# Generalising the late one-hot table path to a list of tables, and moving the late table's load and rounding to a later point

A Trainium2 kernel in raw Bass, reviewed for correctness before it was run.

## The reference

~~~python
import numpy as np
import jax
import jax.numpy as jnp
def _softmax(x, axis=-1):
    return jax.nn.softmax(x, axis=axis)
def _gelu(x):
    return jax.nn.gelu(x, approximate=True)
def _silu(x):
    return jax.nn.silu(x)
def _sigmoid(x):
    return jax.nn.sigmoid(x)
def _layernorm(x, axis=-1, eps=1e-05):
    m = jnp.mean(x, axis=axis, keepdims=True)
    v = jnp.var(x, axis=axis, keepdims=True)
    return (x - m) / jnp.sqrt(v + eps)
def _scatter_add(tgt, idx, src, axis=0):
    return tgt.at[idx].add(src)
def _segment_sum(src, seg, n):
    return jax.ops.segment_sum(src, seg, n)
kernel_name = 'mk_dlrm_tower_d1_rec_r8_6c358f'
def setup_inputs(seed: int=0):
    np.random.seed(seed)
    _w = jnp.asarray
    def _rec_inputs():
        import jax
        import jax.numpy as jnp
        _tk = jax.random.key(seed)
        ids = jnp.stack([jax.random.randint(jax.random.fold_in(_tk, 200 + f), (512,), 0, v, jnp.int32) for f, v in enumerate([12500, 1000, 1250, 1250, 1000, 1000, 12500, 1250, 125000, 12500, 12500, 1250, 1000, 1250, 1000, 12500, 1000, 12500, 1250, 1250, 12500, 1250, 1250, 12500, 1250, 1000])], axis=1)
        tbl_0 = 0.05 * jax.random.normal(jax.random.fold_in(_tk, 500 + 0), (12500, 128), jnp.float32)
        tbl_1 = 0.05 * jax.random.normal(jax.random.fold_in(_tk, 500 + 1), (1000, 128), jnp.float32)
        tbl_2 = 0.05 * jax.random.normal(jax.random.fold_in(_tk, 500 + 2), (1250, 128), jnp.float32)
        tbl_3 = 0.05 * jax.random.normal(jax.random.fold_in(_tk, 500 + 3), (1250, 128), jnp.float32)
        tbl_4 = 0.05 * jax.random.normal(jax.random.fold_in(_tk, 500 + 4), (1000, 128), jnp.float32)
        tbl_5 = 0.05 * jax.random.normal(jax.random.fold_in(_tk, 500 + 5), (1000, 128), jnp.float32)
        tbl_6 = 0.05 * jax.random.normal(jax.random.fold_in(_tk, 500 + 6), (12500, 128), jnp.float32)
        tbl_7 = 0.05 * jax.random.normal(jax.random.fold_in(_tk, 500 + 7), (1250, 128), jnp.float32)
        tbl_8 = 0.05 * jax.random.normal(jax.random.fold_in(_tk, 500 + 8), (125000, 128), jnp.float32)
        tbl_9 = 0.05 * jax.random.normal(jax.random.fold_in(_tk, 500 + 9), (12500, 128), jnp.float32)
        tbl_10 = 0.05 * jax.random.normal(jax.random.fold_in(_tk, 500 + 10), (12500, 128), jnp.float32)
        tbl_11 = 0.05 * jax.random.normal(jax.random.fold_in(_tk, 500 + 11), (1250, 128), jnp.float32)
        tbl_12 = 0.05 * jax.random.normal(jax.random.fold_in(_tk, 500 + 12), (1000, 128), jnp.float32)
        tbl_13 = 0.05 * jax.random.normal(jax.random.fold_in(_tk, 500 + 13), (1250, 128), jnp.float32)
        tbl_14 = 0.05 * jax.random.normal(jax.random.fold_in(_tk, 500 + 14), (1000, 128), jnp.float32)
        tbl_15 = 0.05 * jax.random.normal(jax.random.fold_in(_tk, 500 + 15), (12500, 128), jnp.float32)
        tbl_16 = 0.05 * jax.random.normal(jax.random.fold_in(_tk, 500 + 16), (1000, 128), jnp.float32)
        tbl_17 = 0.05 * jax.random.normal(jax.random.fold_in(_tk, 500 + 17), (12500, 128), jnp.float32)
        tbl_18 = 0.05 * jax.random.normal(jax.random.fold_in(_tk, 500 + 18), (1250, 128), jnp.float32)
        tbl_19 = 0.05 * jax.random.normal(jax.random.fold_in(_tk, 500 + 19), (1250, 128), jnp.float32)
        tbl_20 = 0.05 * jax.random.normal(jax.random.fold_in(_tk, 500 + 20), (12500, 128), jnp.float32)
        tbl_21 = 0.05 * jax.random.normal(jax.random.fold_in(_tk, 500 + 21), (1250, 128), jnp.float32)
        tbl_22 = 0.05 * jax.random.normal(jax.random.fold_in(_tk, 500 + 22), (1250, 128), jnp.float32)
        tbl_23 = 0.05 * jax.random.normal(jax.random.fold_in(_tk, 500 + 23), (12500, 128), jnp.float32)
        tbl_24 = 0.05 * jax.random.normal(jax.random.fold_in(_tk, 500 + 24), (1250, 128), jnp.float32)
        tbl_25 = 0.05 * jax.random.normal(jax.random.fold_in(_tk, 500 + 25), (1000, 128), jnp.float32)
        _rk = jax.random.fold_in(_tk, 7)
        r_dense_proj = -0.000520686 + 1.00062 * jax.random.normal(jax.random.fold_in(_rk, 101), (512, 128), jnp.float32)
        W_top1 = 0.0405887 * jax.random.normal(jax.random.fold_in(_tk, 801), (607, 512), jnp.float32)
        W_top2 = 0.0441942 * jax.random.normal(jax.random.fold_in(_tk, 802), (512, 256), jnp.float32)
        W_top3 = 0.0625 * jax.random.normal(jax.random.fold_in(_tk, 803), (256, 1), jnp.float32)
        b_top1 = jnp.zeros((512,), jnp.float32)
        b_top2 = jnp.zeros((256,), jnp.float32)
        return (r_dense_proj, ids, tbl_0, tbl_1, tbl_2, tbl_3, tbl_4, tbl_5, tbl_6, tbl_7, tbl_8, tbl_9, tbl_10, tbl_11, tbl_12, tbl_13, tbl_14, tbl_15, tbl_16, tbl_17, tbl_18, tbl_19, tbl_20, tbl_21, tbl_22, tbl_23, tbl_24, tbl_25, W_top1, b_top1, W_top2, b_top2, W_top3)
    r_dense_proj, ids, tbl_0, tbl_1, tbl_2, tbl_3, tbl_4, tbl_5, tbl_6, tbl_7, tbl_8, tbl_9, tbl_10, tbl_11, tbl_12, tbl_13, tbl_14, tbl_15, tbl_16, tbl_17, tbl_18, tbl_19, tbl_20, tbl_21, tbl_22, tbl_23, tbl_24, tbl_25, W_top1, b_top1, W_top2, b_top2, W_top3 = _rec_inputs()
    def _L0_rec_setup():
        import jax, jax.numpy as jnp
        import numpy as np
        key = jax.random.key(seed)
        k1, k2 = jax.random.split(key)
        B, N_SPARSE, D = (2048, 26, 128)
        dense_proj = jax.random.normal(k1, (B, D), dtype=jnp.float32)
        sparse_embs = jax.random.normal(k2, (B, N_SPARSE, D), dtype=jnp.float32)
        return {'dense_proj': dense_proj, 'sparse_embs': sparse_embs}
    _L0_rec_all = _L0_rec_setup()
    _L0_rec_in = {k: v for k, v in _L0_rec_all.items() if k in ()}
    del _L0_rec_all
    return {'r_dense_proj': r_dense_proj, 'ids': ids, 'tbl_0': tbl_0, 'tbl_1': tbl_1, 'tbl_2': tbl_2, 'tbl_3': tbl_3, 'tbl_4': tbl_4, 'tbl_5': tbl_5, 'tbl_6': tbl_6, 'tbl_7': tbl_7, 'tbl_8': tbl_8, 'tbl_9': tbl_9, 'tbl_10': tbl_10, 'tbl_11': tbl_11, 'tbl_12': tbl_12, 'tbl_13': tbl_13, 'tbl_14': tbl_14, 'tbl_15': tbl_15, 'tbl_16': tbl_16, 'tbl_17': tbl_17, 'tbl_18': tbl_18, 'tbl_19': tbl_19, 'tbl_20': tbl_20, 'tbl_21': tbl_21, 'tbl_22': tbl_22, 'tbl_23': tbl_23, 'tbl_24': tbl_24, 'tbl_25': tbl_25, 'W_top1': W_top1, 'b_top1': b_top1, 'W_top2': W_top2, 'b_top2': b_top2, 'W_top3': W_top3}
def reference(r_dense_proj, ids, tbl_0, tbl_1, tbl_2, tbl_3, tbl_4, tbl_5, tbl_6, tbl_7, tbl_8, tbl_9, tbl_10, tbl_11, tbl_12, tbl_13, tbl_14, tbl_15, tbl_16, tbl_17, tbl_18, tbl_19, tbl_20, tbl_21, tbl_22, tbl_23, tbl_24, tbl_25, W_top1, b_top1, W_top2, b_top2, W_top3):
    import jax
    import jax.numpy as jnp
    def _L0_rec_ref(dense_proj, sparse_embs):
        import jax, jax.numpy as jnp
        import numpy as np
        all_vecs = jnp.concatenate([dense_proj[:, None, :], sparse_embs], axis=1)
        n = all_vecs.shape[1]
        interactions = jnp.einsum('bnd,bmd->bnm', all_vecs, all_vecs)
        rows, cols = np.triu_indices(n, k=1)
        interact_flat = interactions[:, rows, cols]
        return jnp.concatenate([dense_proj, interact_flat], axis=1)
    e = jnp.stack([tbl_0[ids[:, 0]], tbl_1[ids[:, 1]], tbl_2[ids[:, 2]], tbl_3[ids[:, 3]], tbl_4[ids[:, 4]], tbl_5[ids[:, 5]], tbl_6[ids[:, 6]], tbl_7[ids[:, 7]], tbl_8[ids[:, 8]], tbl_9[ids[:, 9]], tbl_10[ids[:, 10]], tbl_11[ids[:, 11]], tbl_12[ids[:, 12]], tbl_13[ids[:, 13]], tbl_14[ids[:, 14]], tbl_15[ids[:, 15]], tbl_16[ids[:, 16]], tbl_17[ids[:, 17]], tbl_18[ids[:, 18]], tbl_19[ids[:, 19]], tbl_20[ids[:, 20]], tbl_21[ids[:, 21]], tbl_22[ids[:, 22]], tbl_23[ids[:, 23]], tbl_24[ids[:, 24]], tbl_25[ids[:, 25]]], axis=1)
    z = _L0_rec_ref(r_dense_proj, e)
    z = z.reshape(z.shape[0], -1)
    h = jnp.concatenate([z, r_dense_proj], axis=1)
    h = jnp.maximum(h @ W_top1 + b_top1, 0.0)
    h = jnp.maximum(h @ W_top2 + b_top2, 0.0)
    y = h @ W_top3
    return y
_drawn_inputs = setup_inputs
def setup_inputs(seed=0):
    import zlib
    import numpy as np
    out = dict(_drawn_inputs(seed))
    spreads = {'b_top1': (0.0, 0.1), 'b_top2': (0.0, 0.1)}
    factors = {}
    for name, (base, spread) in spreads.items():
        noise = np.random.default_rng([zlib.crc32(name.encode()), seed]).standard_normal(out[name].shape)
        drawn = base * np.exp(spread * noise) if base else spread * noise
        out[name] = jnp.asarray(drawn.astype(out[name].dtype))
    for name, factor in factors.items():
        out[name] = (out[name] * factor).astype(out[name].dtype)
    return out
~~~

## The kernel before

This version passed the check below.

~~~python
from contextlib import ExitStack
import concourse.bass as bass
from concourse import mybir
from concourse.alu_op_type import AluOpType as ALU
F32 = mybir.dt.float32
BF16 = mybir.dt.bfloat16
F16 = mybir.dt.float16
F32R = mybir.dt.float32r
U32 = mybir.dt.uint32
ACT = mybir.ActivationFunctionType
P = 128
Q = 32
NQ = P // Q
BANK = 512
PER_BANK = BANK // P
GRAM_PARTS = 4
BUSY = (0, 0, 0, 0, 4, 3)
BUSY_SQUARE = 4
TABS = 4
DMA = 16
HOT = (1, 4, 5, 12, 14, 16, 25)
LATE = 2
LATE_TILES = 3
HOT_ROWS_MAX = 2048
HOT_P = 125
RECT_ROWS = (3, 3, 3, 3, 3, 3, 4, 4)
def build(nc, dense, ids, tables, W1, b1, W2, b2, W3, out):
    B, D = dense.shape
    NF = len(tables)
    NV = NF + 1
    T = B // P
    H1, H2 = W2.shape
    C1, C2 = H1 // P, H2 // P
    CH = C1 // 2
    NPAIR = NV * (NV - 1) // 2
    GB = Q // 2
    assert D == P and W1.shape[0] == 2 * D + NPAIR and sum(RECT_ROWS) == NV - 1 and B == BANK
    NH = len(HOT)
    HK = tables[HOT[0]].shape[0] // HOT_P
    LK = tables[LATE].shape[0] // HOT_P
    rows_on = [HK] * NH + [LK]
    assert all(tables[f].shape[0] == n * HOT_P <= HOT_ROWS_MAX for f, n in zip(HOT + (LATE,), rows_on))
    turned_v = [v for v in range(NV) if v - 1 not in HOT]
    groups = [turned_v[i:min(i + PER_BANK, len(turned_v) - 1)] for i in range(0, len(turned_v) - 1, PER_BANK)]
    groups.append(turned_v[-1:])
    NG = len(groups)
    assert NG == 6 and NG >= NH - 1
    TL = T - LATE_TILES
    late = slice(TL * P, B)
    groups_at = [groups] * TL + [[[v for v in vs if v != LATE + 1] for vs in groups]] * LATE_TILES
    group_of = {v: q for q, vs in enumerate(groups) for v in vs}
    def runs(vs):
        found = []
        for i, v in enumerate(vs):
            if found and found[-1][1] + found[-1][2] == v:
                found[-1][2] += 1
            else:
                found.append([i, v, 1])
        return found
    rects = []
    place = 0
    for i, n in enumerate(RECT_ROWS):
        a0 = sum(RECT_ROWS[:i])
        rects.append((a0, a0 + n, place))
        place += n * (NV - a0 - 1)
    NZ = place
    NR = -(-NZ // P)
    assert NR == 3
    ends = [next((i + 1 for i, x in enumerate(rects[1:]) if x[2] >= (r + 1) * P), len(rects)) for r in range(NR)]
    rects_of = [rects[0 if r == 0 else ends[r - 1]:ends[r]] for r in range(NR)]
    w1_runs = []
    row = D
    for a0, a1, place in rects:
        for a in range(a0, a1):
            k = place + (a - a0) * (NV - a0 - 1) + a - a0
            n = NV - 1 - a
            first = min(n, P - k % P)
            w1_runs += [(row, k, first)] + [(row + first, k + first, n - first)] * (n > first)
            row += n
    with ExitStack() as ctx:
        def sb(name, shape, dt=F32):
            return ctx.enter_context(nc.sbuf_tensor(name, shape, dt))
        def ps(name, shape):
            return ctx.enter_context(nc.psum_tensor(name, shape, F32))
        def sem(name):
            return ctx.enter_context(nc.semaphore(name))
        idx = sb("idx", [P, T, NF], U32)
        hot_ids = sb("hot_ids", [P, NH + 1, T], F16)
        minus_row_relu = sb("minus_row_relu", [P, 1])
        minus_row = sb("minus_row", [P, 2])
        ids_all = sb("ids_all", [P, 2, B], F16)
        onehot = sb("onehot", [P, 2, HK, B], F32R)
        late_onehot = sb("late_onehot", [P, LK, LATE_TILES * P], F32R)
        hot_tab = sb("hot_tab", [HOT_P, TABS, max(HK, LK) * D])
        high = sb("high", [HOT_P, 2, max(HK, LK) * D], F32R)
        low = sb("low", [HOT_P, 2, max(HK, LK) * D], F32R)
        dense_sb = sb("dense_sb", [P, T, D])
        emb = sb("emb", [P, 2, NF, D])
        ident = sb("ident", [P, P])
        ident16 = sb("ident16", [P, P], F16)
        VT = sb("VT", [P, B, NV])
        denseT = sb("denseT", [P, B])
        Z = sb("Z", [P, NV - 1, Q])
        packed = sb("packed", [P, NR * P])
        ZT = sb("ZT", [P, NR, P])
        h1 = sb("h1", [P, C1, P])
        h2 = sb("h2", [P, C2, P])
        y = sb("y", [1, B])
        w1_dense = sb("w1_dense", [P, 2, H1])
        w1_sum = sb("w1_sum", [P, H1])
        w1_pair = sb("w1_pair", [P, NR, H1])
        w2 = sb("w2", [P, C1, H2])
        rows = sb("rows", [C1 + 2 * C2, P])
        cols = sb("cols", [P, C1 + 2 * C2])
        turn_ps = ps("turn_ps", [P, 2, PER_BANK, P])
        gram_ps = ps("gram_ps", [P, 2, BANK])
        h1_ps = ps("h1_ps", [P, 2, PER_BANK, P])
        zt_ps = ps("zt_ps", [P, PER_BANK, P])
        h2_own = ps("h2_own", [P, PER_BANK, P])
        hot_ps = h1_ps
        late_ps = h2_own[:, PER_BANK - LATE_TILES:, :].rearrange("d t b -> d (t b)")
        ids_ps = h2_own
        h2_ps = [zt_ps[:, 0], h2_own[:, 0]]
        y_ps = zt_ps[0:1, 1]
        chunk_ps = [zt_ps[:, 0], h2_own[:, 0], zt_ps[:, 2]]
        ids_in = sem("ids_in")
        hot_in = [sem(f"hot_in{h}") for h in range(NH + 1)]
        dense_in = sem("dense_in")
        rows_in = sem("rows_in")
        w1_dense_in = sem("w1_dense_in")
        w1_pair_in = sem("w1_pair_in")
        w2_in = sem("w2_in")
        gathered = [[sem(f"gathered{i}_{f}") for f in range(NF)] for i in range(2)]
        ident_zero = sem("ident_zero")
        ident_ready = sem("ident_ready")
        ident16_ready = sem("ident16_ready")
        minus_row_ready = sem("minus_row_ready")
        w1_zero = sem("w1_zero")
        psum_zero = sem("psum_zero")
        pad_zero = sem("pad_zero")
        rows_turned = sem("rows_turned")
        cols_ready = sem("cols_ready")
        w1_sum_ready = sem("w1_sum_ready")
        hot_ids_ready = sem("hot_ids_ready")
        ids_spread = sem("ids_spread")
        ids_copied = sem("ids_copied")
        onehot_ready = sem("onehot_ready")
        first_high_ready = sem("first_high_ready")
        high_ready = sem("high_ready")
        low_ready = sem("low_ready")
        picked = sem("picked")
        late_onehot_ready = sem("late_onehot_ready")
        late_picked = sem("late_picked")
        vt_late = sem("vt_late")
        vt_hot = sem("vt_hot")
        turned = sem("turned")
        vt_act = sem("vt_act")
        vt_dve = sem("vt_dve")
        denseT_ready = sem("denseT_ready")
        gram_done = sem("gram_done")
        z_ready = sem("z_ready")
        packed_ready = sem("packed_ready")
        zt_done = sem("zt_done")
        zt_copied = sem("zt_copied")
        h1_done = sem("h1_done")
        h1_act = sem("h1_act")
        h1_dve = sem("h1_dve")
        h2_done = sem("h2_done")
        h2_act = sem("h2_act")
        h2_dve = sem("h2_dve")
        y_done = sem("y_done")
        y_ready = sem("y_ready")
        y_out = sem("y_out")
        def wait_high(eng, h):
            if h == 0:
                eng.wait_ge(first_high_ready, 1)
            else:
                eng.wait_ge(high_ready, h)
        def vt_copies(copy, t, q):
            for i, v, n in runs(groups_at[t][q]):
                src = turn_ps[:, q % 2, i:i + n, :].rearrange("d v b -> d b v")
                last = copy(VT[:, t * P:(t + 1) * P, v:v + n], src)
            return last
        block = ctx.enter_context(nc.Block())
        @block.sync
        def _(sp):
            sp.dma_start(idx[:], ids.rearrange("(t p) f -> p t f", p=P)).then_inc(ids_in, DMA)
            for h, f in enumerate(HOT + (LATE,)):
                if h >= TABS:
                    sp.wait_ge(low_ready, h - TABS + 1)
                sp.dma_start(hot_tab[:, h % TABS, 0:rows_on[h] * D], tables[f].rearrange("(p k) d -> p (k d)", p=HOT_P)
                             ).then_inc(hot_in[h], DMA)
                if h == 0:
                    sp.dma_start(dense_sb[:], dense.rearrange("(t p) d -> p t d", p=P)).then_inc(dense_in, DMA)
                    sp.dma_start(rows[0:C1, :], b1.rearrange("(c p) -> c p", p=P)).then_inc(rows_in, DMA)
                    sp.dma_start(rows[C1:C1 + C2, :], b2.rearrange("(c p) -> c p", p=P)).then_inc(rows_in, DMA)
                    sp.dma_start(rows[C1 + C2:, :], W3.rearrange("(c p) o -> c (p o)", p=P)).then_inc(rows_in, DMA)
            sp.wait_ge(w1_zero, 1)
            for row, k, n in w1_runs:
                sp.dma_start(w1_pair[k % P:k % P + n, k // P, :], W1[row:row + n, :]).then_inc(w1_pair_in, DMA)
            for t in range(T):
                s = slice(t * P, (t + 1) * P)
                sp.wait_ge(y_ready, t + 1)
                sp.dma_start(out[s, :].rearrange("b o -> o b"), y[:, s]).then_inc(y_out, DMA)
            sp.wait_ge(y_out, DMA * T)
        @block.gpsimd
        def _(pool):
            pool.memset(ident[:], 0.0).then_inc(ident_zero, 1)
            pool.wait_ge(ident_zero, 1)
            pool.affine_select(out=ident[:], in_=ident[:], compare_op=ALU.not_equal, fill=1.0, base=0,
                               pattern=[[-1, P]], channel_multiplier=1).then_inc(ident_ready, 1)
            for i, n in enumerate((HK, LK)):
                pool.iota(minus_row[:, i:i + 1], [[0, 1]], base=0, channel_multiplier=-n,
                          allow_small_or_imprecise_dtypes=True).then_inc(minus_row_ready, 1)
            pool.memset(w1_pair[:], 0.0).then_inc(w1_zero, 1)
            pool.wait_ge(ids_in, DMA)
            for t in range(T):
                for v in sum(groups_at[t], [])[1:]:
                    f = v - 1
                    if t >= 2:
                        pool.wait_ge(turned, (t - 2) * NG + group_of[v] + 1)
                    pool.indirect_dma_start(emb[:, t % 2, f, :], None, tables[f],
                                            bass.IndirectOffsetOnAxis(idx[:, t, f:f + 1], 0)
                                            ).then_inc(gathered[t % 2][f], DMA)
        @block.tensor
        def _(pe):
            def spread_ids(h):
                if h == 0:
                    pe.wait_ge(hot_ids_ready, 1)
                    pe.wait_ge(ident16_ready, 1)
                else:
                    pe.wait_ge(ids_copied, h)
                for t in range(T):
                    last = pe.matmul(ids_ps[:, t, :], hot_ids[:, h, t:t + 1].to_broadcast([P, P]), ident16[:],
                                     start=True, stop=True)
                last.then_inc(ids_spread, 1)
            def pick(h):
                pe.wait_ge(hot_in[h], DMA)
                if h >= 2:
                    pe.wait_ge(vt_hot, h - 1)
                acc = hot_ps[:, h % 2].rearrange("d t b -> d (t b)")
                for part in range(2):
                    if part == 0:
                        wait_high(pe, h)
                    else:
                        pe.wait_ge(low_ready, h + 1)
                    for k in range(HK):
                        w = [high, low][part][:, h % 2, k * D:(k + 1) * D]
                        if part == 0:
                            pe.wait_ge(onehot_ready, h * HK + k + 1)
                        last = pe.matmul(acc, w, onehot[0:HOT_P, h % 2, k, :],
                                         start=(part == 0 and k == 0), stop=(part == 1 and k == HK - 1))
                last.then_inc(picked, 1)
            def pick_late():
                pe.wait_ge(zt_copied, NR * (TL - 1) + 2)
                wait_high(pe, NH)
                pe.wait_ge(low_ready, NH + 1)
                pe.wait_ge(late_onehot_ready, 1)
                for part in range(2):
                    for k in range(LK):
                        last = pe.matmul(late_ps, [high, low][part][:, NH % 2, k * D:(k + 1) * D],
                                         late_onehot[0:HOT_P, k, :],
                                         start=(part == 0 and k == 0), stop=(part == 1 and k == LK - 1))
                last.then_inc(late_picked, 1)
            def turn(t, q):
                i = t * NG + q
                if i >= 2:
                    pe.wait_ge([vt_act, vt_dve][q % 2], i // 2)
                for at, v in enumerate(groups_at[t][q]):
                    if v == 0:
                        pe.wait_ge(dense_in, DMA)
                        rows_of = dense_sb[:, t, :]
                    else:
                        pe.wait_ge(gathered[t % 2][v - 1], DMA * (t // 2 + 1))
                        rows_of = emb[:, t % 2, v - 1, :]
                    last = pe.transpose(turn_ps[:, q % 2, at, :], rows_of, ident[:])
                last.then_inc(turned, 1)
            def gram(t, part):
                if part > 0:
                    return gram_part(t, part)
                if t == 0:
                    pe.wait_ge(vt_hot, NH)
                    pe.wait_ge(psum_zero, 1)
                else:
                    pe.wait_ge(z_ready, NR * t)
                if t >= TL:
                    pe.wait_ge(vt_late, 1)
                pe.wait_ge(vt_act, (t + 1) * NG // 2)
                pe.wait_ge(vt_dve, (t + 1) * NG // 2)
                gram_part(t, part)
            def gram_part(t, part):
                for g in range(part * Q // GRAM_PARTS, (part + 1) * Q // GRAM_PARTS):
                    for j in range(NQ):
                        v = VT[:, t * P + j * Q + g, :]
                        c = (g % GB) * NV
                        last = pe.matmul(gram_ps[j * Q:j * Q + NV, g // GB, c:c + NV], v, v,
                                         start=True, stop=True, tile_position=(0, j * Q))
                if part == GRAM_PARTS - 1:
                    last.then_inc(gram_done, 1)
            def keep_busy(n, bank):
                for _ in range(n):
                    pe.matmul(bank, ident[:], ident[:], start=True, stop=True)
            def layer1_dense(t, half):
                if t == 0:
                    pe.wait_ge(w1_sum_ready, 1)
                    pe.wait_ge(vt_hot, NH)
                else:
                    pe.wait_ge(h1_act, CH * t)
                    pe.wait_ge(h1_dve, CH * t)
                pe.wait_ge(denseT_ready, t + 1)
                for o in range(half * CH, (half + 1) * CH):
                    pe.matmul(h1_ps[:, o // CH, o % CH, :], w1_sum[:, o * P:(o + 1) * P],
                              denseT[:, t * P:(t + 1) * P], start=(o % CH == 0), stop=False, skip_group_check=True)
            def turn_pairs(t, r):
                if r == 0:
                    if t == 0:
                        pe.wait_ge(cols_ready, 1)
                    else:
                        pe.wait_ge(y_ready, t)
                if r == 1:
                    if t == 0:
                        pe.wait_ge(ids_copied, NH + 1)
                    else:
                        pe.wait_ge(h2_dve, t)
                if r == 2:
                    pe.wait_ge(pad_zero, 1)
                    pe.wait_ge(zt_copied, NR * t + 1)
                pe.wait_ge(packed_ready, NR * t + r + 1)
                pe.transpose(chunk_ps[r], packed[:, r * P:(r + 1) * P], ident[:]).then_inc(zt_done, 1)
            def layer1_pairs(t, r):
                if t == 0:
                    pe.wait_ge(w1_pair_in, DMA * len(w1_runs))
                pe.wait_ge(zt_copied, NR * t + r + 1)
                for o in range(C1):
                    last = pe.matmul(h1_ps[:, o // CH, o % CH, :], w1_pair[:, r, o * P:(o + 1) * P], ZT[:, r, :],
                                     start=False, stop=(r == NR - 1), skip_group_check=True)
                    if r == NR - 1 and o % CH == CH - 1:
                        last.then_inc(h1_done, 1)
            def layer2(t):
                if t == 0:
                    pe.wait_ge(w2_in, DMA)
                if t == TL - 1:
                    pe.wait_ge(vt_late, 1)
                for k in range(C1):
                    pe.wait_ge([h1_act, h1_dve][k // CH], CH * t + k % CH + 1)
                    for o in range(C2):
                        last = pe.matmul(h2_ps[o], w2[:, k, o * P:(o + 1) * P], h1[:, k, :],
                                         start=(k == 0), stop=(k == C1 - 1))
                last.then_inc(h2_done, 1)
            def layer3(t):
                for k in range(C2):
                    pe.wait_ge([h2_act, h2_dve][k], t + 1)
                    last = pe.matmul(y_ps, cols[:, C1 + C2 + k:C1 + C2 + k + 1], h2[:, k, :],
                                     start=(k == 0), stop=(k == C2 - 1))
                last.then_inc(y_done, 1)
            pe.wait_ge(ident_ready, 1)
            keep_busy(0, zt_ps[:, 2, :])
            spread_ids(0)
            keep_busy(0, zt_ps[:, 2, :])
            for h in range(NH):
                spread_ids(h + 1)
                pick(h)
                if h >= 2:
                    turn(0, h - 2)
                if h == 0:
                    pe.wait_ge(rows_in, 3 * DMA)
                    pe.transpose(zt_ps[:, 0, 0:C1 + 2 * C2], rows[:], ident[0:C1 + 2 * C2, 0:C1 + 2 * C2]
                                 ).then_inc(rows_turned, 1)
            for q in range(NH - 2, NG):
                turn(0, q)
            for t in range(T - 1):
                for part in range(GRAM_PARTS):
                    gram(t, part)
                turn(t + 1, 0)
                layer1_dense(t, 0)
                turn_pairs(t, 0)
                turn(t + 1, 1)
                turn_pairs(t, 1)
                layer1_dense(t, 1)
                layer1_pairs(t, 0)
                turn_pairs(t, 2)
                if t < T - 2:
                    turn(t + 1, 2)
                layer1_pairs(t, 1)
                if t == TL - 1:
                    pick_late()
                layer1_pairs(t, 2)
                if t < T - 2:
                    turn(t + 1, 3)
                    layer2(t)
                    for q in range(4, NG):
                        turn(t + 1, q)
                    layer3(t)
                else:
                    turn(t + 1, 2)
                    layer2(t)
                    layer3(t)
                    for q in range(3, NG - 1):
                        turn(t + 1, q)
            t = T - 1
            layer1_dense(t, 0)
            layer1_dense(t, 1)
            turn(t, NG - 1)
            pe.wait_ge(h2_dve, T - 1)
            keep_busy(2, h2_own[:, 0, :])
            gram(t, 0)
            gram(t, 1)
            gram(t, 2)
            gram(t, 3)
            keep_busy(4, h2_own[:, 0, :])
            turn_pairs(t, 0)
            turn_pairs(t, 1)
            layer1_pairs(t, 0)
            turn_pairs(t, 2)
            layer1_pairs(t, 1)
            layer1_pairs(t, 2)
            layer2(t)
            layer3(t)
        @block.scalar
        def _(act):
            def copy_ids(h):
                act.wait_ge(ids_spread, h + 1)
                if h >= 2:
                    act.wait_ge(onehot_ready, (h - 1) * HK)
                act.activation(ids_all[:, h % 2, :], ids_ps[:].rearrange("p t b -> p (t b)"), ACT.Identity,
                               bias=minus_row[:, h // NH:h // NH + 1]).then_inc(ids_copied, 1)
            def round_high(h):
                act.wait_ge(hot_in[h], DMA)
                if h >= 2:
                    act.wait_ge(picked, h - 1)
                act.copy(high[:, h % 2, 0:rows_on[h] * D], hot_tab[:, h % TABS, 0:rows_on[h] * D]).then_inc(high_ready, 1)
            def copy_picked(h):
                act.wait_ge(picked, h + 1)
                act.copy(VT[:, :, HOT[h] + 1], hot_ps[:, h % 2].rearrange("d t b -> d (t b)")).then_inc(vt_hot, 1)
            def copy_late():
                act.wait_ge(late_picked, 1)
                act.copy(VT[:, late, LATE + 1], late_ps).then_inc(vt_late, 1)
            def copy_turned(t, q):
                act.wait_ge(turned, t * NG + q + 1)
                if q == 0:
                    act.copy(denseT[:, t * P:(t + 1) * P], turn_ps[:, 0, 0, :]).then_inc(denseT_ready, 1)
                vt_copies(act.copy, t, q).then_inc(vt_act, 1)
            def copy_pairs(t, r):
                act.wait_ge(zt_done, NR * t + r + 1)
                if t >= 1:
                    act.wait_ge(h1_done, 2 * t)
                act.copy(ZT[:, r, :], chunk_ps[r]).then_inc(zt_copied, 1)
            def relu1(t):
                act.wait_ge(h1_done, 2 * t + 1)
                if t == 0:
                    act.wait_ge(cols_ready, 1)
                else:
                    act.wait_ge(h2_done, t)
                for o in range(CH):
                    act.activation(h1[:, o, :], h1_ps[:, 0, o, :], ACT.Relu, bias=cols[:, o:o + 1]
                                   ).then_inc(h1_act, 1)
            def relu2(t):
                act.wait_ge(h2_done, t + 1)
                if t >= 1:
                    act.wait_ge(y_done, t)
                act.activation(h2[:, 0, :], h2_ps[0], ACT.Relu, bias=cols[:, C1:C1 + 1]).then_inc(h2_act, 1)
            def copy_y(t):
                act.wait_ge(y_done, t + 1)
                act.copy(y[:, t * P:(t + 1) * P], y_ps).then_inc(y_ready, 1)
            act.wait_ge(minus_row_ready, 2)
            act.activation(minus_row_relu[:], minus_row[:, 0:1], ACT.Relu)
            copy_ids(0)
            for h in range(NH):
                copy_ids(h + 1)
                round_high(h + 1)
                if h == 1:
                    act.dma_start(w1_dense[:, 0, :], W1[0:D, :]).then_inc(w1_dense_in, DMA)
                    act.dma_start(w1_dense[:, 1, :], W1[D + NPAIR:, :]).then_inc(w1_dense_in, DMA)
                    act.dma_start(w2[:], W2.rearrange("(c p) o -> p c o", p=P)).then_inc(w2_in, DMA)
                copy_picked(h)
                if h >= 2 and h % 2 == 0:
                    copy_turned(0, h - 2)
            for q in range(NH - 2 + NH % 2, NG, 2):
                copy_turned(0, q)
            for t in range(T - 1):
                copy_turned(t + 1, 0)
                for r in range(NR):
                    copy_pairs(t, r)
                if t < T - 2:
                    copy_turned(t + 1, 2)
                if t == TL - 1:
                    copy_late()
                relu1(t)
                if t == T - 2:
                    copy_turned(t + 1, 2)
                relu2(t)
                if t < T - 2:
                    copy_turned(t + 1, 4)
                copy_y(t)
                if t == T - 2:
                    copy_turned(t + 1, 4)
            t = T - 1
            for r in range(NR):
                copy_pairs(t, r)
            relu1(t)
            relu2(t)
            copy_y(t)
        @block.vector
        def _(dve):
            def split(h):
                if h >= 2:
                    dve.wait_ge(picked, h - 1)
                dve.wait_ge(ids_copied, h + 1)
                for k in range(HK):
                    dve.tensor_scalar(onehot[:, h % 2, k, :], ids_all[:, h % 2, :], float(k), None,
                                      ALU.is_equal).then_inc(onehot_ready, 1)
                lower(h)
            def lower(h):
                w = slice(0, rows_on[h] * D)
                if h == NH:
                    dve.wait_ge(picked, h - 1)
                wait_high(dve, h)
                dve.tensor_tensor(low[:, h % 2, w], hot_tab[:, h % TABS, w], high[:, h % 2, w].bitcast(F32),
                                  ALU.subtract).then_inc(low_ready, 1)
            def late_onehots():
                dve.wait_ge(ids_copied, NH + 1)
                for k in range(LK):
                    last = dve.tensor_scalar(late_onehot[:, k, :], ids_all[:, NH % 2, late], float(k), None,
                                             ALU.is_equal)
                last.then_inc(late_onehot_ready, 1)
            def copy_turned(t, q):
                dve.wait_ge(turned, t * NG + q + 1)
                vt_copies(dve.tensor_copy, t, q).then_inc(vt_dve, 1)
            def square(t):
                dve.wait_ge(gram_done, t + 1)
                src = gram_ps[:, :, 0:GB * NV].rearrange("p h (g a) -> p a h g", a=NV)
                for r in range(NR):
                    a0, a1 = rects_of[r][0][0], rects_of[r][-1][1]
                    dve.transpose(Z[:, a0:a1, :], src[:, a0:a1]).then_inc(z_ready, 1)
                    dve.wait_ge(z_ready, NR * t + r + 1)
                    if t >= 1:
                        dve.wait_ge(zt_done, NR * t)
                    for a0, a1, place in rects_of[r]:
                        w = NV - 1 - a0
                        dst = packed[:, place:place + (a1 - a0) * w].rearrange("p (a n) -> p a n", n=w)
                        last = dve.tensor_copy(dst, Z[:, a0:a1, a0 + 1:NV])
                    last.then_inc(packed_ready, 1)
            def relu1(t):
                if t >= 1:
                    dve.wait_ge(h2_done, t)
                dve.wait_ge(h1_done, 2 * t + 2)
                for o in range(CH, C1):
                    dve.tensor_scalar(h1[:, o, :], h1_ps[:, 1, o - CH, :], cols[:, o:o + 1], 0.0, ALU.add, ALU.max
                                      ).then_inc(h1_dve, 1)
            def relu2(t):
                dve.wait_ge(h2_done, t + 1)
                if t >= 1:
                    dve.wait_ge(y_done, t)
                dve.tensor_scalar(h2[:, 1, :], h2_ps[1], cols[:, C1 + 1:C1 + 2], 0.0, ALU.add, ALU.max
                                  ).then_inc(h2_dve, 1)
            dve.memset(gram_ps[:], 0.0).then_inc(psum_zero, 1)
            dve.memset(packed[:, NZ:], 0.0).then_inc(pad_zero, 1)
            dve.wait_ge(ident_ready, 1)
            dve.tensor_copy(ident16[:], ident[:]).then_inc(ident16_ready, 1)
            dve.wait_ge(ids_in, DMA)
            for h, f in enumerate(HOT + (LATE,)):
                last = dve.tensor_copy(hot_ids[:, h, :], idx[:, :, f])
            last.then_inc(hot_ids_ready, 1)
            dve.wait_ge(hot_in[0], DMA)
            dve.tensor_copy(high[:, 0, 0:HK * D], hot_tab[:, 0, 0:HK * D]).then_inc(first_high_ready, 1)
            for h in range(NH):
                split(h)
                if h >= 4 and h % 2 == 0:
                    copy_turned(0, h - 3)
                if h == 2:
                    dve.wait_ge(rows_turned, 1)
                    dve.tensor_copy(cols[:], zt_ps[:, 0, 0:C1 + 2 * C2]).then_inc(cols_ready, 1)
            for q in range(NH - 3 | 1, NG, 2):
                copy_turned(0, q)
            dve.wait_ge(w1_dense_in, 2 * DMA)
            dve.tensor_tensor(w1_sum[:], w1_dense[:, 0, :], w1_dense[:, 1, :], ALU.add).then_inc(w1_sum_ready, 1)
            lower(NH)
            for t in range(T - 1):
                if t == TL - 1:
                    late_onehots()
                square(t)
                copy_turned(t + 1, 1)
                relu1(t)
                if t < T - 2:
                    copy_turned(t + 1, 3)
                relu2(t)
                for q in range(5 if t < T - 2 else 3, NG, 2):
                    copy_turned(t + 1, q)
            t = T - 1
            square(t)
            relu1(t)
            relu2(t)
NF_IN = 26
_INS = ["r_dense_proj", "ids"] + [f"tbl_{f}" for f in range(NF_IN)] + ["W_top1", "b_top1", "W_top2", "b_top2", "W_top3"]
def kernel(**inputs):
    import numpy as np
    import concourse.bacc as bacc
    from concourse.bass_utils import run_bass_kernel_spmd
    nc = bacc.Bacc("TRN2", target_bir_lowering=False, num_devices=1)
    arrays, args = {}, []
    for name in _INS:
        a = np.ascontiguousarray(inputs[name])
        dt = U32 if name == "ids" else mybir.dt.from_np(a.dtype)
        arrays[f"in_{name}"] = a
        args.append(nc.dram_tensor(f"in_{name}", a.shape, dt, kind="ExternalInput").ap())
    B = inputs["ids"].shape[0]
    out = nc.dram_tensor("out_y", (B, 1), F32, kind="ExternalOutput").ap()
    dense, ids, tables, top = args[0], args[1], args[2:2 + NF_IN], args[2 + NF_IN:]
    build(nc, dense, ids, tables, *top, out)
    return run_bass_kernel_spmd(nc, [arrays], core_ids=[0]).results[0]["out_y"]
~~~

## The change

The single late table, picked by one-hot matmuls rather than gathered for the last tiles, becomes a list `LATE` of (table, tile count) pairs. Each entry gets its own trip number through `late_at`. The late table's load is queued behind the W1 rows, and its rounding to `high` moves after the hot loop, so neither holds up the start. The late product takes the bank `h2_own` from column 0, so an entry could cover all four tiles. The list still holds one entry, table 2 over three tiles.

~~~diff
--- before.py
+++ after.py
@@ -18,10 +18,9 @@
 BUSY_SQUARE = 4
 TABS = 4
 DMA = 16
 HOT = (1, 4, 5, 12, 14, 16, 25)
-LATE = 2
-LATE_TILES = 3
+LATE = ((2,3),)
 HOT_ROWS_MAX = 2048
 HOT_P = 125
 RECT_ROWS = (3, 3, 3, 3, 3, 3, 4, 4)
 def build(nc, dense, ids, tables, W1, b1, W2, b2, W3, out):
@@ -36,19 +35,22 @@
     GB = Q // 2
     assert D == P and W1.shape[0] == 2 * D + NPAIR and sum(RECT_ROWS) == NV - 1 and B == BANK
     NH = len(HOT)
     HK = tables[HOT[0]].shape[0] // HOT_P
-    LK = tables[LATE].shape[0] // HOT_P
-    rows_on = [HK] * NH + [LK]
-    assert all(tables[f].shape[0] == n * HOT_P <= HOT_ROWS_MAX for f, n in zip(HOT + (LATE,), rows_on))
+    LATE_FS = tuple(f for f, _ in LATE)
+    LK = tables[LATE_FS[0]].shape[0] // HOT_P
+    NL = len(LATE)
+    rows_on = [HK] * NH + [LK] * NL
+    assert all(tables[f].shape[0] == n * HOT_P <= HOT_ROWS_MAX for f, n in zip(HOT + LATE_FS, rows_on))
     turned_v = [v for v in range(NV) if v - 1 not in HOT]
     groups = [turned_v[i:min(i + PER_BANK, len(turned_v) - 1)] for i in range(0, len(turned_v) - 1, PER_BANK)]
     groups.append(turned_v[-1:])
     NG = len(groups)
     assert NG == 6 and NG >= NH - 1
-    TL = T - LATE_TILES
-    late = slice(TL * P, B)
-    groups_at = [groups] * TL + [[[v for v in vs if v != LATE + 1] for vs in groups]] * LATE_TILES
+    late_at = {T - n - 1: (i, f, n) for i, (f, n) in enumerate(LATE)}
+    assert sorted(late_at) == list(range(NL)) == [i for i, _, _ in late_at.values()]
+    groups_at = [[[v for v in vs if all(v != f + 1 or t < T - n for f, n in LATE)] for vs in groups]
+                 for t in range(T)]
     group_of = {v: q for q, vs in enumerate(groups) for v in vs}
     def runs(vs):
         found = []
         for i, v in enumerate(vs):
@@ -84,14 +86,14 @@
             return ctx.enter_context(nc.psum_tensor(name, shape, F32))
         def sem(name):
             return ctx.enter_context(nc.semaphore(name))
         idx = sb("idx", [P, T, NF], U32)
-        hot_ids = sb("hot_ids", [P, NH + 1, T], F16)
+        hot_ids = sb("hot_ids", [P, NH + NL, T], F16)
         minus_row_relu = sb("minus_row_relu", [P, 1])
         minus_row = sb("minus_row", [P, 2])
         ids_all = sb("ids_all", [P, 2, B], F16)
         onehot = sb("onehot", [P, 2, HK, B], F32R)
-        late_onehot = sb("late_onehot", [P, LK, LATE_TILES * P], F32R)
+        late_onehot = sb("late_onehot", [P, LK, LATE[0][1] * P], F32R)
         hot_tab = sb("hot_tab", [HOT_P, TABS, max(HK, LK) * D])
         high = sb("high", [HOT_P, 2, max(HK, LK) * D], F32R)
         low = sb("low", [HOT_P, 2, max(HK, LK) * D], F32R)
         dense_sb = sb("dense_sb", [P, T, D])
@@ -117,15 +119,15 @@
         h1_ps = ps("h1_ps", [P, 2, PER_BANK, P])
         zt_ps = ps("zt_ps", [P, PER_BANK, P])
         h2_own = ps("h2_own", [P, PER_BANK, P])
         hot_ps = h1_ps
-        late_ps = h2_own[:, PER_BANK - LATE_TILES:, :].rearrange("d t b -> d (t b)")
+        late_ps = h2_own.rearrange("d t b -> d (t b)")
         ids_ps = h2_own
         h2_ps = [zt_ps[:, 0], h2_own[:, 0]]
         y_ps = zt_ps[0:1, 1]
         chunk_ps = [zt_ps[:, 0], h2_own[:, 0], zt_ps[:, 2]]
         ids_in = sem("ids_in")
-        hot_in = [sem(f"hot_in{h}") for h in range(NH + 1)]
+        hot_in = [sem(f"hot_in{h}") for h in range(NH + NL)]
         dense_in = sem("dense_in")
         rows_in = sem("rows_in")
         w1_dense_in = sem("w1_dense_in")
         w1_pair_in = sem("w1_pair_in")
@@ -184,21 +186,25 @@
         block = ctx.enter_context(nc.Block())
         @block.sync
         def _(sp):
             sp.dma_start(idx[:], ids.rearrange("(t p) f -> p t f", p=P)).then_inc(ids_in, DMA)
-            for h, f in enumerate(HOT + (LATE,)):
+            def load_table(h, f):
                 if h >= TABS:
                     sp.wait_ge(low_ready, h - TABS + 1)
                 sp.dma_start(hot_tab[:, h % TABS, 0:rows_on[h] * D], tables[f].rearrange("(p k) d -> p (k d)", p=HOT_P)
                              ).then_inc(hot_in[h], DMA)
-                if h == 0:
-                    sp.dma_start(dense_sb[:], dense.rearrange("(t p) d -> p t d", p=P)).then_inc(dense_in, DMA)
-                    sp.dma_start(rows[0:C1, :], b1.rearrange("(c p) -> c p", p=P)).then_inc(rows_in, DMA)
-                    sp.dma_start(rows[C1:C1 + C2, :], b2.rearrange("(c p) -> c p", p=P)).then_inc(rows_in, DMA)
-                    sp.dma_start(rows[C1 + C2:, :], W3.rearrange("(c p) o -> c (p o)", p=P)).then_inc(rows_in, DMA)
+            load_table(0, HOT[0])
+            sp.dma_start(dense_sb[:], dense.rearrange("(t p) d -> p t d", p=P)).then_inc(dense_in, DMA)
+            sp.dma_start(rows[0:C1, :], b1.rearrange("(c p) -> c p", p=P)).then_inc(rows_in, DMA)
+            sp.dma_start(rows[C1:C1 + C2, :], b2.rearrange("(c p) -> c p", p=P)).then_inc(rows_in, DMA)
+            sp.dma_start(rows[C1 + C2:, :], W3.rearrange("(c p) o -> c (p o)", p=P)).then_inc(rows_in, DMA)
+            for h in range(1, NH):
+                load_table(h, HOT[h])
             sp.wait_ge(w1_zero, 1)
             for row, k, n in w1_runs:
                 sp.dma_start(w1_pair[k % P:k % P + n, k // P, :], W1[row:row + n, :]).then_inc(w1_pair_in, DMA)
+            for i in range(NL):
+                load_table(NH + i, LATE_FS[i])
             for t in range(T):
                 s = slice(t * P, (t + 1) * P)
                 sp.wait_ge(y_ready, t + 1)
                 sp.dma_start(out[s, :].rearrange("b o -> o b"), y[:, s]).then_inc(y_out, DMA)
@@ -250,17 +256,17 @@
                             pe.wait_ge(onehot_ready, h * HK + k + 1)
                         last = pe.matmul(acc, w, onehot[0:HOT_P, h % 2, k, :],
                                          start=(part == 0 and k == 0), stop=(part == 1 and k == HK - 1))
                 last.then_inc(picked, 1)
-            def pick_late():
-                pe.wait_ge(zt_copied, NR * (TL - 1) + 2)
-                wait_high(pe, NH)
-                pe.wait_ge(low_ready, NH + 1)
-                pe.wait_ge(late_onehot_ready, 1)
+            def pick_late(t, i, f, n):
+                pe.wait_ge(zt_copied, NR * t + 2)
+                wait_high(pe, NH + i)
+                pe.wait_ge(low_ready, NH + i + 1)
+                pe.wait_ge(late_onehot_ready, i + 1)
                 for part in range(2):
                     for k in range(LK):
-                        last = pe.matmul(late_ps, [high, low][part][:, NH % 2, k * D:(k + 1) * D],
-                                         late_onehot[0:HOT_P, k, :],
+                        last = pe.matmul(late_ps[:, 0:n * P], [high, low][part][:, (NH + i) % 2, k * D:(k + 1) * D],
+                                         late_onehot[0:HOT_P, k, 0:n * P],
                                          start=(part == 0 and k == 0), stop=(part == 1 and k == LK - 1))
                 last.then_inc(late_picked, 1)
             def turn(t, q):
                 i = t * NG + q
@@ -282,10 +288,10 @@
                     pe.wait_ge(vt_hot, NH)
                     pe.wait_ge(psum_zero, 1)
                 else:
                     pe.wait_ge(z_ready, NR * t)
-                if t >= TL:
-                    pe.wait_ge(vt_late, 1)
+                if t > 0:
+                    pe.wait_ge(vt_late, min(t, NL))
                 pe.wait_ge(vt_act, (t + 1) * NG // 2)
                 pe.wait_ge(vt_dve, (t + 1) * NG // 2)
                 gram_part(t, part)
             def gram_part(t, part):
@@ -318,9 +324,9 @@
                     else:
                         pe.wait_ge(y_ready, t)
                 if r == 1:
                     if t == 0:
-                        pe.wait_ge(ids_copied, NH + 1)
+                        pe.wait_ge(ids_copied, NH + NL)
                     else:
                         pe.wait_ge(h2_dve, t)
                 if r == 2:
                     pe.wait_ge(pad_zero, 1)
@@ -338,10 +344,10 @@
                         last.then_inc(h1_done, 1)
             def layer2(t):
                 if t == 0:
                     pe.wait_ge(w2_in, DMA)
-                if t == TL - 1:
-                    pe.wait_ge(vt_late, 1)
+                if t in late_at:
+                    pe.wait_ge(vt_late, t + 1)
                 for k in range(C1):
                     pe.wait_ge([h1_act, h1_dve][k // CH], CH * t + k % CH + 1)
                     for o in range(C2):
                         last = pe.matmul(h2_ps[o], w2[:, k, o * P:(o + 1) * P], h1[:, k, :],
@@ -353,11 +359,9 @@
                     last = pe.matmul(y_ps, cols[:, C1 + C2 + k:C1 + C2 + k + 1], h2[:, k, :],
                                      start=(k == 0), stop=(k == C2 - 1))
                 last.then_inc(y_done, 1)
             pe.wait_ge(ident_ready, 1)
-            keep_busy(0, zt_ps[:, 2, :])
             spread_ids(0)
-            keep_busy(0, zt_ps[:, 2, :])
             for h in range(NH):
                 spread_ids(h + 1)
                 pick(h)
                 if h >= 2:
@@ -365,8 +369,10 @@
                 if h == 0:
                     pe.wait_ge(rows_in, 3 * DMA)
                     pe.transpose(zt_ps[:, 0, 0:C1 + 2 * C2], rows[:], ident[0:C1 + 2 * C2, 0:C1 + 2 * C2]
                                  ).then_inc(rows_turned, 1)
+            for h in range(NH + 1, NH + NL):
+                spread_ids(h)
             for q in range(NH - 2, NG):
                 turn(0, q)
             for t in range(T - 1):
                 for part in range(GRAM_PARTS):
@@ -381,10 +387,10 @@
                 turn_pairs(t, 2)
                 if t < T - 2:
                     turn(t + 1, 2)
                 layer1_pairs(t, 1)
-                if t == TL - 1:
-                    pick_late()
+                if t in late_at:
+                    pick_late(t, *late_at[t])
                 layer1_pairs(t, 2)
                 if t < T - 2:
                     turn(t + 1, 3)
                     layer2(t)
@@ -422,20 +428,20 @@
                 act.wait_ge(ids_spread, h + 1)
                 if h >= 2:
                     act.wait_ge(onehot_ready, (h - 1) * HK)
                 act.activation(ids_all[:, h % 2, :], ids_ps[:].rearrange("p t b -> p (t b)"), ACT.Identity,
-                               bias=minus_row[:, h // NH:h // NH + 1]).then_inc(ids_copied, 1)
+                               bias=minus_row[:, int(h >= NH):int(h >= NH) + 1]).then_inc(ids_copied, 1)
             def round_high(h):
                 act.wait_ge(hot_in[h], DMA)
                 if h >= 2:
                     act.wait_ge(picked, h - 1)
                 act.copy(high[:, h % 2, 0:rows_on[h] * D], hot_tab[:, h % TABS, 0:rows_on[h] * D]).then_inc(high_ready, 1)
             def copy_picked(h):
                 act.wait_ge(picked, h + 1)
                 act.copy(VT[:, :, HOT[h] + 1], hot_ps[:, h % 2].rearrange("d t b -> d (t b)")).then_inc(vt_hot, 1)
-            def copy_late():
-                act.wait_ge(late_picked, 1)
-                act.copy(VT[:, late, LATE + 1], late_ps).then_inc(vt_late, 1)
+            def copy_late(t, i, f, n):
+                act.wait_ge(late_picked, i + 1)
+                act.copy(VT[:, (T - n) * P:, f + 1], late_ps[:, 0:n * P]).then_inc(vt_late, 1)
             def copy_turned(t, q):
                 act.wait_ge(turned, t * NG + q + 1)
                 if q == 0:
                     act.copy(denseT[:, t * P:(t + 1) * P], turn_ps[:, 0, 0, :]).then_inc(denseT_ready, 1)
@@ -466,26 +472,31 @@
             act.activation(minus_row_relu[:], minus_row[:, 0:1], ACT.Relu)
             copy_ids(0)
             for h in range(NH):
                 copy_ids(h + 1)
-                round_high(h + 1)
+                if h + 1 < NH:
+                    round_high(h + 1)
                 if h == 1:
                     act.dma_start(w1_dense[:, 0, :], W1[0:D, :]).then_inc(w1_dense_in, DMA)
                     act.dma_start(w1_dense[:, 1, :], W1[D + NPAIR:, :]).then_inc(w1_dense_in, DMA)
                     act.dma_start(w2[:], W2.rearrange("(c p) o -> p c o", p=P)).then_inc(w2_in, DMA)
                 copy_picked(h)
                 if h >= 2 and h % 2 == 0:
                     copy_turned(0, h - 2)
+            for h in range(NH + 1, NH + NL):
+                copy_ids(h)
             for q in range(NH - 2 + NH % 2, NG, 2):
                 copy_turned(0, q)
+            for i in range(NL):
+                round_high(NH + i)
             for t in range(T - 1):
                 copy_turned(t + 1, 0)
                 for r in range(NR):
                     copy_pairs(t, r)
                 if t < T - 2:
                     copy_turned(t + 1, 2)
-                if t == TL - 1:
-                    copy_late()
+                if t in late_at:
+                    copy_late(t, *late_at[t])
                 relu1(t)
                 if t == T - 2:
                     copy_turned(t + 1, 2)
                 relu2(t)
@@ -511,18 +522,20 @@
                                       ALU.is_equal).then_inc(onehot_ready, 1)
                 lower(h)
             def lower(h):
                 w = slice(0, rows_on[h] * D)
-                if h == NH:
+                if h >= NH:
                     dve.wait_ge(picked, h - 1)
                 wait_high(dve, h)
                 dve.tensor_tensor(low[:, h % 2, w], hot_tab[:, h % TABS, w], high[:, h % 2, w].bitcast(F32),
                                   ALU.subtract).then_inc(low_ready, 1)
-            def late_onehots():
-                dve.wait_ge(ids_copied, NH + 1)
+            def late_onehots(i, f, n):
+                dve.wait_ge(ids_copied, NH + i + 1)
+                if i >= 1:
+                    dve.wait_ge(late_picked, i)
                 for k in range(LK):
-                    last = dve.tensor_scalar(late_onehot[:, k, :], ids_all[:, NH % 2, late], float(k), None,
-                                             ALU.is_equal)
+                    last = dve.tensor_scalar(late_onehot[:, k, 0:n * P], ids_all[:, (NH + i) % 2, (T - n) * P:],
+                                             float(k), None, ALU.is_equal)
                 last.then_inc(late_onehot_ready, 1)
             def copy_turned(t, q):
                 dve.wait_ge(turned, t * NG + q + 1)
                 vt_copies(dve.tensor_copy, t, q).then_inc(vt_dve, 1)
@@ -557,9 +570,9 @@
             dve.memset(packed[:, NZ:], 0.0).then_inc(pad_zero, 1)
             dve.wait_ge(ident_ready, 1)
             dve.tensor_copy(ident16[:], ident[:]).then_inc(ident16_ready, 1)
             dve.wait_ge(ids_in, DMA)
-            for h, f in enumerate(HOT + (LATE,)):
+            for h, f in enumerate(HOT + LATE_FS):
                 last = dve.tensor_copy(hot_ids[:, h, :], idx[:, :, f])
             last.then_inc(hot_ids_ready, 1)
             dve.wait_ge(hot_in[0], DMA)
             dve.tensor_copy(high[:, 0, 0:HK * D], hot_tab[:, 0, 0:HK * D]).then_inc(first_high_ready, 1)
@@ -573,12 +586,12 @@
             for q in range(NH - 3 | 1, NG, 2):
                 copy_turned(0, q)
             dve.wait_ge(w1_dense_in, 2 * DMA)
             dve.tensor_tensor(w1_sum[:], w1_dense[:, 0, :], w1_dense[:, 1, :], ALU.add).then_inc(w1_sum_ready, 1)
-            lower(NH)
             for t in range(T - 1):
-                if t == TL - 1:
-                    late_onehots()
+                if t in late_at:
+                    lower(NH + late_at[t][0])
+                    late_onehots(*late_at[t])
                 square(t)
                 copy_turned(t + 1, 1)
                 relu1(t)
                 if t < T - 2:
~~~

## The check

The check is the build for the chip, then a run in the instruction-level simulator with its race detector on. The run must end, and the outputs must be finite and agree with the reference within bounds. The ways it can end:

A. it passes
B. a data race: two accesses to the same memory (SBUF, PSUM or DRAM) that nothing orders, a PSUM bank conflict among them
C. a semaphore race: a wait that different increments can meet, or an increment or clear that is not ordered with a wait and can change what the wait sees
D. deadlock or hang: instructions wait on each other for ever, whether the build finds the cycle, the simulator stops, or the run times out
E. NaN or inf turns up in an output or on the way
F. wrong values: finite, but they differ from the reference by more than the check allows
G. a read of memory that was never written or still holds another tile's data, or an access out of bounds
H. the build refuses the kernel: no space, an operand or instruction that the hardware rules do not allow, or a check of the builder such as low-precision accumulation
I. the chip stops the program with an error

## The review, before the run

Constants: T=4, NH=7, NL=1, HK=8, LK=10. `late_at` is {0: (0, 2, 3)}, and its assert holds. `groups_at` drops v=3 for t≥1, as before. No use of `TL`, `late` or `LATE_TILES` remains, and the new loops over `range(NH + 1, NH + NL)` are empty.

**`h2_own` (largest change).** `late_ps` moves from columns 128..511 to 0..383, so it now covers `chunk_ps[1]` and `h2_ps[1]`.
- The earlier reader `copy_ids(7)` is ordered by `pe.wait_ge(ids_copied, NH + NL)` = 8 in `turn_pairs(0, 1)`, which PE runs before `pick_late`.
- ACT's read of `chunk_ps[1]` is ordered by `pe.wait_ge(zt_copied, NR * t + 2)` = 2.
- After `pick_late`, PE next writes the bank in `layer2(0)`, which first waits `pe.wait_ge(vt_late, t + 1)` = 1, so `copy_late` has finished reading.
- DVE reads the bank only in `relu2`, after `h2_done`. `turn_pairs(1, 1)` then waits `h2_dve` ≥ 1.
- The late group is closed by `stop` before `layer2` opens its own with `start=(k == 0)`. The overlap is therefore sequential, with no bank collision or lost accumulation.

**`hot_tab` slot 3.** Its old content is table h=3. The late load waits `low_ready` ≥ 7-4+1 = 4, so `lower(3)` is done. `lower(3)` itself waited for `round_high(3)`. The new data is guarded by `hot_in[7]`, and DVE sees it through `high_ready` ≥ 7.

**`high` and `low` slot 1.** Both last served h=5. `round_high(7)` waits `picked` ≥ 6, and `pick(5)` itself waited `low_ready` ≥ 6, so DVE's read of `high` is covered too. `lower(7)` waits `picked` ≥ 6.

**Counts.** `high_ready` receives six increments for h=1..6 and a seventh from the moved `round_high(7)`; `wait_high(7)` asks for 7. `low_ready` reaches 8, and `pick_late` asks for 8. `late_onehot_ready`, `late_picked` and `vt_late` each reach 1, and no wait asks for more: `min(t, NL)` is 1 for t=1..3.

**Deadlock.** SP reaches the late load after `w1_zero`, a Pool memset that precedes the gathers, and `low_ready` ≥ 4. Neither depends on later work. ACT waits for `hot_in[7]` after the hot loop, where its extra `copy_turned` range (6, 6, 2) is empty. DVE's `lower(NH)` still follows `w1_sum` and precedes `square(0)`, so its order is unchanged. PE reaches `pick_late` after `turn(1, 2)`, which needs `vt_act` ≥ 4. ACT supplies that in `copy_turned(1, 0)`, ahead of its wait on `late_picked`. No cycle appears.

**Indices and data.**
- `late_onehot` is [P, 10, 384]. DVE writes it in full from `ids_all[:, 1, 128:]`, and PE reads partitions 0..124.
- `ids_all` slot 1 is rewritten by `copy_ids(7)` only after `onehot_ready` ≥ 48, when the h=5 one-hots are done.
- `int(h >= NH)` equals the old `h // NH` for h=0..7.
- `copy_late` writes `VT[:, 128:, 3]`, the same span as before.
- The 384 fp32 output columns stay in one bank.
- The removed `keep_busy(0, ...)` calls emitted nothing.
- SBUF sizes, dtypes and numerics are unchanged: the one-hot high/low sums are the same.

**Least trust.** `late_ps = h2_own.rearrange(...)` calls `rearrange` on the tensor handle itself, where the rest of the code indexes an on-chip tensor first, as in `ids_ps[:].rearrange`. If the handle lacks the method, the build stops there. A handle that supports slicing plausibly offers reshaping too. The slice `late_ps[:, 0:n * P]` after a rearrange has a precedent in `src[:, a0:a1]`.

Chances: A 82%, B 4%, C 1%, D 3%, E 1%, F 2%, G 1%, H 5%, I 1%.

Forecast: A.

## The result

The version passed the check.

## Why

With the one entry `(2,3)`, `late_at` is `{0: (0, 2, 3)}`. Most waits therefore take the values they had in the passing version: `zt_copied` ≥ 2, `vt_late` ≥ 1, `low_ready` ≥ 8. Three things really move: the place of the late product in `h2_own`, the late table's load, and its rounding.

**The bank `h2_own`.** The late product now occupies columns 0..383 instead of 128..511, so it overlaps `chunk_ps[1]` and `h2_ps[1]`.
- `ids_ps` is last read by `copy_ids(7)`. PE passes `pe.wait_ge(ids_copied, NH + NL)`, which is 8, in `turn_pairs(0, 1)`, ahead of `pick_late`.
- `chunk_ps[1]` is read by the second `copy_pairs`. `pe.wait_ge(zt_copied, NR * t + 2)` orders that read. `layer1_pairs(0, 1)`, just before `pick_late`, already waits for the same 2, so the wait inside `pick_late` is a second guard.
- After `pick_late`, PE next writes the bank in `layer2(0)`, which first waits `pe.wait_ge(vt_late, t + 1)`, raised by `copy_late`. ACT also runs `copy_late` ahead of `relu1(0)`, whose `h1_act` the same `layer2` needs.
- The next transpose into the bank, in `turn_pairs(1, 1)`, waits `h2_dve` ≥ 1.

The overlap also needs that no other user of columns 0..127 stands on PE between `pick_late` and the `vt_late` wait in `layer2(0)`. Another PE write to those columns placed there, without its own wait for `vt_late`, could overwrite the late product before `copy_late` has read it. This was not run.

**Table slot and the split.** The late load reuses `hot_tab` slot 3 after `low_ready` ≥ 4, so `lower(3)` has read table 3. `round_high(7)` reuses slot 1 of `high` after `picked` ≥ 6, and `pick(5)` had itself waited `low_ready` ≥ 6. `lower(7)` then follows `high_ready` ≥ 7.

The guard `if h + 1 < NH:` keeps the count at seven. Without it `round_high(7)` would run twice. The second write of `high` could meet the read by `lower(7)`, which `high_ready` ≥ 7 had already released. This was not run.

**No cycle.** SP queues the W1 rows after an early Pool memset, then the late load. ACT waits for `hot_in[7]` only after all hot picks are copied, and nothing SP needs before it issues the late load lies behind that wait. On DVE `lower(7)` and `late_onehots` still precede `square(0)`, so the order there is unchanged.

**Values.** `groups_at` drops v=3 for tiles 1 to 3, and `copy_late` writes `VT[:, 128:, 3]` for those same tiles. The one-hots come from `ids_all[:, 1, 128:]`.

**Not settled.** Only the version before and this one were run, with no wait left out, so the runs do not show which waits are needed. A longer `LATE` was not run. By the code, three entries would hang: ACT's `copy_ids(9)` waits `onehot_ready` ≥ 64, and only NH·HK = 56 increments exist.

## On a chip

By the Trainium skill's PSUM page, two engines on one bank and quadrant at once raise an error on the chip, so `h2_own` rests on the same semaphores there. By its DMA page all issuing engines share the same 16 DMA engines, and no chip run is shown that tells what the late load behind the W1 rows does to the time before `square(0)`.

## The review in hindsight

The forecast was right. The deciding step was the list for `h2_own`: every earlier reader and the next PE writer of columns 0..127 were matched with a wait and its number. The move of the rounding was closed by the count "six increments for h=1..6 and a seventh from the moved `round_high(7)`".

The place named as least trusted, `h2_own.rearrange(...)` on the handle, built without complaint; the pass decides it.

One flaw lies in the intent: it says an entry "could cover all four tiles". `late_at` uses the key `T - n - 1`, which is -1 for n = 4, and the assert on `sorted(late_at)` refuses that. The review checked the assert only for the entry present. It also did not carry the new loops beyond one entry, where the hot-loop counts in `copy_ids` and `round_high` set a limit. Neither affects this version.

The review did not mention that `layer1_pairs(0, 1)` already enforces `zt_copied` ≥ 2 before `pick_late`, so the quoted wait is not the only guard.

## What to carry to other kernels

When a result moves onto PSUM columns that others use, list the readers and writers before it and the next ones after it, on every engine and for the whole bank and quadrant rather than the columns alone, and match each with a wait and a count or, between two matmuls or transposes of one row tile on PE, with program order. When an instruction that raises a semaphore moves out of a loop, check that the loop no longer issues it and recount the total against every wait. When a single case becomes a list, check the asserts and the old counts at the list's limits as well, because a pass with one entry does not test the others.
